# A change to a kernel

A Trainium2 kernel in raw Bass. Each change is traced through the code before it is run; then its result is given, and at the end why.

## The inputs

From the reference program:

~~~python
kernel_name = 'mk_xattn_ffn_d4_seqx_r8_d59ff1'
~~~

The reference program's inputs, by name, type and shape:

~~~text
x: float32 [4, 256, 128]
ctx_1024: float32 [4, 64, 128]
fside_SxS2_0: float32 [256, 64]
mask_BxS_bf1: bool [4, 256]
L0_xattn_Wq: float32 [128, 128]
L0_xattn_Wk: float32 [128, 128]
L0_xattn_Wv: float32 [128, 128]
L0_xattn_Wo: float32 [128, 128]
L0_ffn_Wr: float32 [128, 8]
L0_ffn_W1: float32 [8, 128, 512]
L0_ffn_W2: float32 [8, 512, 128]
L1_xattn_fm_w: float32 [8, 8]
L1_xattn_fm_b: float32 [8]
L1_xattn_fc_w: float32 [128, 256]
L1_xattn_fc_b: float32 [128]
L1_ffn_gate_w: float32 [16, 128]
L1_ffn_Wg: float32 [16, 512, 128]
L1_ffn_Wu: float32 [16, 512, 128]
L1_ffn_Wd: float32 [16, 128, 512]
L1_ffn_Sg: float32 [256, 128]
L1_ffn_Su: float32 [256, 128]
L1_ffn_Sd: float32 [128, 256]
L2_xattn_W_q: float32 [128, 128]
L2_xattn_W_k: float32 [128, 128]
L2_xattn_W_v: float32 [128, 128]
L2_xattn_W_o: float32 [128, 128]
L2_ffn_Wr: float32 [128, 16]
L2_ffn_Wg: float32 [16, 128, 64]
L2_ffn_Wu: float32 [16, 128, 64]
L2_ffn_Wd: float32 [16, 64, 128]
L2_ffn_Sg: float32 [128, 128]
L2_ffn_Su: float32 [128, 128]
L2_ffn_Sd: float32 [128, 128]
L3_xattn_Wq: float32 [16, 128, 64]
L3_xattn_Wk: float32 [16, 128, 64]
L3_xattn_Wv: float32 [16, 128, 64]
L3_xattn_Wo: float32 [1024, 128]
L3_ffn_router_w: float32 [8, 128]
L3_ffn_gate_w: float32 [8, 352, 128]
L3_ffn_up_w: float32 [8, 352, 128]
L3_ffn_down_w: float32 [8, 128, 352]
~~~

## The kernel

This version passes the check below. Parts that the changes do not touch are left out, as marked.

~~~python
import math
from contextlib import ExitStack
import concourse.bass as bass
from concourse import mybir
ALU = mybir.AluOpType
ACT = mybir.ActivationFunctionType
AX = mybir.AxisListType
F32 = mybir.dt.float32
BF16 = mybir.dt.bfloat16
I32 = mybir.dt.int32
U8 = mybir.dt.uint8
P = 128
D = 128
TOK = 1024
T = TOK // P
B = 4
KEYS = 64
BK = B * KEYS
H = 16
PAIRS = H // 2
HALF = TOK // 2
EPS = 1e-5
# ... lines 23 to 35 left out
def build(nc, x_in, ctxT, fside, qmask, aw0, aw1, fmT, fmb, fcb, aw2, aw3,
          wr0, wr1, wr2, wr3, fw0, fw1, fw2, fw3, sh1, sh2, out):
    with ExitStack() as ctx:
# ... lines 39 to 41 left out
        def S(name):
            if name not in sems:
                sems[name] = ctx.enter_context(nc.semaphore(name.replace(" ", "_")))
            return sems[name]
        bank = [ctx.enter_context(nc.psum_tensor(f"bank{i}", [P, 512], F32)) for i in range(8)]
# ... lines 47 to 50 left out
        mv = sb("mv", [P, T, 2])
        ve = sb("ve", [P, T])
        rstd = sb("rstd", [P, T])
        neghalf = sb("neghalf", [P, T])
# ... lines 55 to 66 left out
        zero_bf = sb("zero_bf", [P, 512], BF16)
# ... lines 68 to 87 left out
        projT = sb("projT", [P, 2, BK])
# ... lines 89 to 96 left out
        PT = sb("PT", [P, 2, 2, 512])
# ... lines 98 to 100 left out
        wqT = sb("wqT", [P, D])
        ones2 = sb("ones2", [P, 2, 32])
        table_try = sb("table_try", [P, 1])
# ... lines 104 to 107 left out
        xbT2 = wring[:, 3, 1024:1536].rearrange("p (j q) -> p j q", j=2)
        qT2 = PT[:, 0, 0, :].rearrange("p (j q) -> p j q", j=2)
        rd2 = PT[:, 0, 1, :].rearrange("p (j q) -> p j q", j=2)
        ob2 = PT[:, 1, 0, :].rearrange("p (j q) -> p j q", j=2)
        kb1 = A_flat[:, 2048:4096].rearrange("p (c b j k) -> p c b j k", c=2, b=B, j=4)
        bias4 = sb("bias4", [P, 4])
        kT3 = kblk[:, 1, :].rearrange("p (i n) -> p i n", i=4)
        A3 = A[:, :, :, :].rearrange("p b (q c s) k -> p q s c b k", q=4, c=2)
        qf1 = kblk[:, 0, :].rearrange("p (j c q) -> p j c q", j=2, c=2)
# ... lines 117 to 122 left out
        mx1 = sb("mx1", [P, 2, 4, 32])
        less = sb("less", [P, 2, 2, KEYS])
        ones1 = sb("ones1", [P, 2, 16])
        vb1 = wring[:, 3, 0:1024].rearrange("p (b c s n) -> p b c s n", b=B, c=PAIRS, s=2)
        vb2 = wring[:, 2, 0:1024].rearrange("p (b j r n) -> p b j r n", b=B, j=4, r=2)
        pe2 = [v[:, :, :, :].rearrange("p j h k -> p (j h k)").rearrange("p (i n) -> p i n", i=4) for v in (lg, pr)]
# ... lines 129 to 156 left out
        eo = sb("eo", [P, 3, P])
# ... lines 158 to 191 left out
        ysum = lg[:, :, :, :].rearrange("p j h k -> p (j h k)").rearrange("p (c t d) -> p c t d", c=2, t=T)
# ... lines 193 to 235 left out
            return wring[:, slot, 0:W_COLS[layer]]
        LOADS = [[0, 0, 0, 0], [2, 2, 2, 2], [6, 6, 6, 6]]
# ... lines 238 to 243 stand in the diff
        last_ln = N_SUB
        @block.sync
        def _(sp):
            x_t = x_in.rearrange("(t p) d -> p t d", p=P)
            sp.dma_start(x[:, 0:4, :], x_t[:, 0:4, :]).then_inc(S("x_in"), 16)
            sp.dma_start(x[:, 4:8, :], x_t[:, 4:8, :]).then_inc(S("x_back"), 16)
# ... lines 250 to 252 left out
            for i, w in enumerate((wr0, wr1, wr2, wr3)):
# ... lines 254 to 331 left out
        def _(pool):
            step = [0]
            def chain(ins):
                ins.then_inc(S("pool_step"), 1)
                step[0] += 1
                pool.wait_ge(S("pool_step"), step[0])
# ... lines 338 to 347 left out
            def later_constants():
# ... lines 349 to 367 left out
                for r in range(2):
                    for half in range(2):
                        c0 = 16 * r + 8 * half
# ... lines 371 to 385 left out
                chain(pool.iota(kstep[:, :, :], pattern=[[0, DIGITS], [1, 8]], base=0, channel_multiplier=0))
                chain(pool.tensor_copy(ident_bf[:, :], ident[:, :]))
# ... lines 388 to 396 stand in the diff
                if layer:
                    pool.wait_ge(S("x_down"), 32)
                    pool.memset(wring[:, 3, 0:1024], 0.0).then_inc(S("vclear"), 1)
                    pool.wait_ge(S("vclear"), EARLIER["vclear"][layer] + 1)
# ... lines 401 to 403 left out
                pool.memset(v[64:128, :, :, 1, n:n + 1], 1.0).then_inc(S("vclear"), 1)
                pool.wait_ge(S("vclear"), EARLIER["vclear"][layer] + 1)
            def experts0():
# ... lines 407 to 413 left out
                def scatter(p, k):
                    pool.wait_ge(S("eo"), 5 * p + k + 1)
# ... lines 416 to 489 left out
        def _(pe):
# ... lines 491 to 523 left out
            def values3():
                def proj(c):
# ... lines 526 to 540 left out
            def values3_first():
# ... lines 542 to 545 left out
                proj, out = values3()
# ... lines 547 to 551 left out
            def values3_beside(i):
                proj, out = values3()
# ... lines 554 to 557 left out
            def keys3():
                def proj(c):
                    if c >= 2:
                        pe.wait_ge(S("projT"), 20 + c - 1)
                    pe.matmul(bank[3 + c % 2][:, 0:BK], aw3_sb[:, 1, c, :], ctx_sb[:, :], start=True, stop=True).then_inc(S("proj"), 1)
                def out(c):
                    q = c // 2
                    if c == 2:
                        pe.wait_ge(S("projT"), 16 + 4)
                    if c % 2 == 0 and q >= 2:
                        pe.wait_ge(S("a_sb"), 22 + 2 * (q - 1))
                    pe.wait_ge(S("projT"), 20 + c + 1)
                    for s in range(2):
                        rows3 = slice(64 * s, 64 * s + 64)
                        mm = pe.matmul(bank[((5, 6), (7, 0))[q % 2][s]][:, (c % 2) * BK:(c % 2 + 1) * BK], aw3_sb[rows3, 0, c, :],
                                       kT3[rows3, c % 4, :], start=True, stop=True)
                        if c % 2:
                            mm.then_inc(S("kmm"), 1)
                proj(0)
                proj(1)
                for c in range(8):
                    out(c)
                    if c + 2 < 8:
                        proj(c + 2)
            def attention(layer):
                nd = ND[layer]
                G0 = {0: 0, 3: 8}[layer]
                if layer == 3:
                    keep_busy(5, 3)
# ... lines 587 to 601 left out
                def turn(g, j):
                    if layer == 3:
                        pe.wait_ge(S("pnorm"), g - G0 + 1)
                    else:
                        pe.wait_ge(S("at_p"), g + 3)
                    for half in range(2):
                        pe.wait_ge(S("at_ptc"), 2 * g + 3 + half)
                        for q in range(4):
                            c = 4 * half + q
                            mm = pe.transpose(bank[4 + half][:, q * P:(q + 1) * P],
                                              pr[:, j, 2 * c:2 * c + 2, :].rearrange("p h k -> p (h k)"), ident[:, :])
                        mm.then_inc(S("at_pt"), 1)
                def values(g, j, b):
                    pe.wait_ge(S("at_res"), g + 1)
                    for half in range(2):
                        pe.wait_ge(S("at_ptc"), 2 * g + 5 + half)
                        for q in range(4):
                            c = 4 * half + q
                            lhs = PT[:, j, half, q * P:(q + 1) * P]
                            if layer == 3:
                                mm = pe.matmul(bank[6 + j][:, 0:D], lhs, VP3[:, b, c, :], start=(c == 0), stop=(c == PAIRS - 1))
                            else:
                                n = 2 * (nd + 1)
                                mm = pe.matmul(bank[6 + j][:, c * n:(c + 1) * n], lhs,
                                               vview(layer)[:, b, c].rearrange("p s n -> p (s n)"), start=True, stop=True)
                    mm.then_inc(S("at_o"), 1)
# ... lines 628 to 637 left out
                for t in range(-2, T + 1):
# ... lines 639 to 646 left out
                    if 0 <= t - back < T:
                        turn(G0 + t - back, (t - back) % 2)
# ... lines 649 to 652 left out
                    if 0 <= t - back < T:
                        values(G0 + t - back, (t - back) % 2, (t - back) // 2)
# ... lines 655 to 662 stand in the diff
                def query(b):
                    if b:
                        pe.wait_ge(S("mxT1"), b)
                    for k in range(2):
                        pe.wait_ge(S("xb2"), 2 * b + k + 1)
                        mm = pe.transpose(bank[4][:, k * P:(k + 1) * P], xb1[:, b % 2, k, :], ident[:, :])
                    mm.then_inc(S("xT2_mm"), 1)
                def features(b):
                    pe.wait_ge(S("xbT2"), b + 1)
                    for c in range(2):
# ... lines 673 to 690 stand in the diff
                        mm = pe.transpose(bank[4][:, k * P:(k + 1) * P], mx1[:, k].rearrange("p i g -> p (i g)"), ident[:, :])
                    mm.then_inc(S("mxT1_mm"), 1)
                def scores(b):
                    pe.wait_ge(S("mxT1"), b + 1)
                    for r in range(2):
                        for i in range(4):
                            if r == 0 and b >= 1:
                                pe.wait_ge(S("exp2"), 4 * (b - 1) + i + 1)
                            rows = slice(32 * i, 32 * i + 32)
                            pe.matmul(bank[i][:, r * 256:(r + 1) * 256],
                                      kb1[rows, r, b, 2 * (i % 2):2 * (i % 2) + 2, :].rearrange("p j k -> p (j k)"),
                                      qf1[rows, b % 2, r, :], start=True, stop=False)
                        for i in range(4):
                            rows = slice(32 * i, 32 * i + 32)
                            mm = pe.matmul(bank[i][:, r * 256:(r + 1) * 256], less[rows, r].rearrange("p s k -> p (s k)"),
# ... lines 706 to 723 stand in the diff
                    for k in range(2):
                        y = bank[7][:, k * D:(k + 1) * D]
                        for c in range(2):
                            pe.matmul(y, ob1[b % 2][:, c, k * P:(k + 1) * P], aw1_sb[:, c, :], start=(c == 0), stop=False)
# ... lines 728 to 746 stand in the diff
                        turn_max(b + 2)
# ... lines 748 to 764 stand in the diff
                        for i in range(4):
                            if r == 0 and b >= 1:
                                pe.wait_ge(S("exp2"), 16 + 4 * (b - 1) + i + 1)
                            rows = slice(32 * i, 32 * i + 32)
                            mm = pe.matmul(bank[i][:, r * 256:(r + 1) * 256], kb2[rows, b, r, :, :].rearrange("p s k -> p (s k)"),
# ... lines 770 to 808 stand in the diff
                    pe.wait_ge(S("f_xn"), T * layer + t + 1)
# ... lines 810 to 824 left out
            def search(layer):
# ... lines 826 to 841 left out
                keep_busy(10, 0)
# ... lines 843 to 848 stand in the diff
            def add_out(layer):
# ... lines 850 to 855 left out
            def gated_steps(layer, steps, q0, wg, wu, wd, src, flag):
# ... lines 857 to 864 left out
                def down(s):
                    m, n, k = steps[s]
                    pe.wait_ge(S(f"h{layer}"), q0 + (s + CREDIT + 1))
                    mm = pe.matmul(bank[6 + n][:, :], wd(m)[0:k, :], hh[0:k, s % 2, :], start=False, stop=flag and s >= ns - 1,
                                   skip_group_check=True)
# ... lines 870 to 935 left out
            def experts2():
# ... lines 937 to 945 left out
                def down(q, wd):
                    pe.wait_ge(S("h2"), q + (CREDIT + 1))
                    pe.matmul(bank[6 + q % 2][:, :], wd, hh[:, q % 2, :], start=False, stop=False,
                              skip_group_check=True).then_inc(S("down2"), 1)
# ... lines 950 to 1142 left out
        def _(act):
            def copy(dst, src):
                return act.activation(dst, src, ACT.Copy)
            def keys0(half, groups):
                for i in groups:
                    act.wait_ge(S("kmm"), 4 * half + i + 1)
                    copy(A[:, 2 * half:2 * half + 2, 4 * i:4 * i + 4, :],
                         bank[4 + i][:, :].rearrange("p (b j k) -> p b j k", b=2, j=4)).then_inc(S("a_sb"), 1)
            def values0():
                act.wait_ge(S("vclear"), 1)
                act.wait_ge(S("vproj"), 1)
                v = vview(0)
                src = bank[3][:, :].rearrange("p (b c s n) -> p b c s n", b=B, c=PAIRS, s=2)
                for s in range(2):
                    copy(v[64 * s:64 * s + 64, :, :, s, 0:ND[0]], src[64 * s:64 * s + 64, :, :, s, :]).then_inc(S("v_sb"), 1)
            def prep(layer):
                nd = ND[layer]
                if layer == 2:
                    act.wait_ge(S("attn_done"), 2)
                    act.wait_ge(S("proj"), 11 + 1)
                    for r in range(2):
                        for s in range(2):
                            act.activation(kb2[:, :, r, s, :], bank[0][:, 0:BK].rearrange("p (b k) -> p b k", b=B), ACT.Copy,
                                           scale=hm4[:, 2 * r + s:2 * r + s + 1]).then_inc(S("projT"), 1)
# ... lines 1167 to 1179 stand in the diff
                    act.wait_ge(S("vclear"), 1 + 1)
                    act.wait_ge(S("vbias"), B)
                    for b in range(B):
                        src = kblk[:, b // 2, (b % 2) * 512:(b % 2) * 512 + 256].rearrange("p (c s n) -> p c s n", c=PAIRS, s=2)
                        for s in range(2):
                            act.activation(vb1[64 * s:64 * s + 64, b, :, s, :], src[64 * s:64 * s + 64, :, s, :],
                                           ACT.Exp).then_inc(S("v_sb"), 1)
            def keys1():
                act.wait_ge(S("bias_col"), 1)
                for c in range(2):
                    act.wait_ge(S("proj"), 1 + c + 1)
                    for j in range(4):
                        act.activation(kb1[:, c, :, j, :], bank[6 + c][:, 0:BK].rearrange("p (b k) -> p b k", b=B), ACT.Exp,
                                       bias=bias4[:, j:j + 1]).then_inc(S("projT"), 1)
            def values3():
                def proj_out(c):
                    act.wait_ge(S("proj"), 3 + c + 1)
                    if c >= 2:
                        act.wait_ge(S("kmm"), 8 + 2 * (c - 1))
                    copy(projT[:, c % 2, :], bank[c % 2][:, 0:BK]).then_inc(S("projT"), 1)
                proj_out(0)
                for c in range(8):
                    if c + 1 < 8:
                        proj_out(c + 1)
                    act.wait_ge(S("kmm"), 8 + 2 * c + 2)
                    for s in range(2):
# ... lines 1206 to 1216 stand in the diff
                def x_out(g, j):
                    act.wait_ge(S("at_s"), g + 1)
                    act.wait_ge(S("at_xT"), g + 3)
                    copy(xaT[:, j, :], bank[2 * j][:, 0:P]).then_inc(S("at_xTc"), 1)
                def exp(g, j):
                    act.wait_ge(S("at_lg"), g + 3)
                    act.wait_ge(S("at_pt"), 2 * g + 2)
                    act.activation(pr[:, j], lg[:, j], ACT.Exp, scale=(1.0 if layer == 0 else SCALE[layer])).then_inc(S("at_p"), 1)
                def turned(g, j):
                    act.wait_ge(S("at_o"), g + 1)
                    for half in range(2):
                        act.wait_ge(S("at_pt"), 2 * g + 5 + half)
                        copy(PT[:, j, half, :], bank[4 + half][:, :]).then_inc(S("at_ptc"), 1)
                def out_turned(g, j):
# ... lines 1231 to 1233 left out
                    copy(onT[:, j, 0:n], bank[6 + j][:, 0:n]).then_inc(S("at_otc"), 1)
# ... lines 1235 to 1248 left out
            def attention1():
                def turned(b):
                    act.wait_ge(S("xT2_mm"), b + 1)
                    copy(xbT1[:, b % 2, :], bank[4][:, 0:256]).then_inc(S("xbT2"), 1)
                def features(b):
                    act.wait_ge(S("q2_mm"), b + 1)
                    act.activation(qf1[:, b % 2, :, :], bank[5][:, :].rearrange("p (c q) -> p c q", c=2), ACT.Exp,
                                   bias=bias_col[:, 0:1]).then_inc(S("qT2"), 1)
                def turned_max(b):
                    act.wait_ge(S("mxT1_mm"), b + 1)
                    copy(mxT1[:, b % 2, :], bank[4][:, 0:256]).then_inc(S("mxT1"), 1)
# ... lines 1260 to 1266 stand in the diff
                turned_max(0)
                for b in range(B):
                    if b + 1 < B:
                        turned(b + 1)
                    exp(b, 0)
                    exp(b, 1)
                    if b + 1 < B:
                        features(b + 1)
                    exp(b, 2)
                    exp(b, 3)
# ... lines 1277 to 1297 stand in the diff
                    copy(xnT[:, c * 512:(c + 1) * 512], bank[c][:, :]).then_inc(S("f_xTc"), 1)
                if layer < 3:
                    act.wait_ge(S("r_shift"), layer + 1)
                    act.activation(rl[:, 0:NP[layer]], rp[:, 0:NP[layer]], ACT.Exp).then_inc(S("r_exp"), 1)
# ... lines 1302 to 1305 left out
            def experts0():
# ... lines 1307 to 1310 left out
                def turned_in(p, i):
# ... lines 1312 to 1315 left out
                    copy(xgT0[:, p % 2, 3 * P * i:3 * P * i + n], bank[2 + i][:, 0:n]).then_inc(S("x_Tc"), 1)
# ... lines 1317 to 1413 left out
        def _(dve):
            step = [0]
            def chain(ins):
                ins.then_inc(S("dve_step"), 1)
                step[0] += 1
                dve.wait_ge(S("dve_step"), step[0])
            def tile_stats(t):
                chain(dve.bn_stats(st6[:, t, :], x[:, t, :]))
                chain(dve.bn_aggr(mv[:, t, :], st6[:, t, :]))
            def half_stats(h):
                for t in range(4 * h, 4 * h + 4):
                    dve.bn_stats(st6[:, t, :], x[:, t, :]).then_inc(S("dve_step"), 1)
                step[0] += 4
                dve.wait_ge(S("dve_step"), step[0])
                for t in range(4 * h, 4 * h + 4):
                    dve.bn_aggr(mv[:, t, :], st6[:, t, :]).then_inc(S("dve_step"), 1)
                step[0] += 4
                dve.wait_ge(S("dve_step"), step[0])
            def variances(n):
# ... lines 1433 to 1439 stand in the diff
                for half in range(2):
                    dve.tensor_tensor(
# ... lines 1442 to 1444 left out
            def keys0():
                for i in range(2, 4):
                    dve.wait_ge(S("kmm"), i + 1)
                    dve.tensor_copy(A[:, 0:2, 4 * i:4 * i + 4, :], bank[4 + i][:, :].rearrange("p (b j k) -> p b j k", b=2, j=4)
                                    ).then_inc(S("kblk"), 1)
            def setup():
# ... lines 1451 to 1480 left out
                both = hm8[0:96, 0:12].rearrange("p (q b) -> p q b", b=6)
                pair_block = of_block[:, :].rearrange("p (q b) -> p q b", b=5)
# ... lines 1483 to 1494 stand in the diff
                    dve.wait_ge(S("vproj"), 1 + b + 1)
                    src = bank[2 + b][:, 0:256].rearrange("p (h s e) -> p h s e", h=H, s=2)
                    dst = kblk[:, b // 2, (b % 2) * 512:(b % 2) * 512 + 256].rearrange("p (h s e) -> p h s e", h=H, s=2)
                    bb = fmb_all[:, :].unsqueeze(1).broadcast_to([P, H, 8])
                    dve.tensor_tensor(dst[:, :, 0, :], src[:, :, 0, :], bb, ALU.add)
                    dve.tensor_tensor(dst[:, :, 1, :], src[:, :, 1, :], bb, ALU.subtract).then_inc(S("vbias"), 1)
            def attention(layer):
# ... lines 1502 to 1532 left out
                def den(g, j):
# ... lines 1534 to 1555 left out
                for t in range(-2, T + 2):
# ... lines 1557 to 1560 left out
                    if layer == 3:
                        if 0 <= t < T:
                            den(G0 + t, t % 2)
# ... lines 1564 to 1571 left out
                        residual(G0 + t - 2, t % 2, t - 2)
                    if t >= 2:
# ... lines 1574 to 1580 stand in the diff
                            dve.wait_ge(S("xT2_mm"), b - 1)
                        dve.tensor_scalar(xb1[:, b % 2, k, :], x[:, t, :], mv[:, t, 0:1], rstd[:, t:t + 1], ALU.subtract,
                                          ALU.mult).then_inc(S("xb2"), 1)
                def maxima(b):
                    for k in range(2):
                        dve.wait_ge(S("s1_mm"), 4 * b + 2 * k + 2)
                        for g in range(2):
                            if b and k + g == 0:
                                dve.wait_ge(S("mxT1_mm"), b)
                            dve.tensor_reduce(mx1[:, k, 2 * g:2 * g + 2, 0:4].rearrange("p i (c s) -> p i c s", c=2),
# ... lines 1591 to 1599 stand in the diff
                def residual(b):
                    dve.wait_ge(S("y2_mm"), b + 1)
# ... lines 1602 to 1623 stand in the diff
                            dve.wait_ge(S("xT2_mm"), 4 + b - 1)
                        dve.tensor_scalar(xb2[:, b % 2, k, :], x[:, t, :], mv[:, t, 0:1], rstd[:, t:t + 1], ALU.subtract,
                                          ALU.mult).then_inc(S("xb2"), 1)
                def clip(b):
                    for h in range(2):
                        dve.wait_ge(S("exp2"), 16 + 4 * b + 2 * h + 2)
# ... lines 1630 to 1638 stand in the diff
                def residual(b):
                    dve.wait_ge(S("y2_mm"), 4 + b + 1)
                    for k in range(2):
                        t = 2 * b + k
                        dve.scalar_tensor_tensor(out=x[:, t, :], in0=bank[7][:, k * D:(k + 1) * D], scalar=qm[:, t:t + 1], in1=x[:, t, :],
                                                 op0=ALU.mult, op1=ALU.add).then_inc(S("res2"), 1)
                def batch_stats(b):
                    dve.wait_ge(S("res2"), 8 + 2 * b + 2)
                    for t in range(2 * b, 2 * b + 2):
# ... lines 1648 to 1653 stand in the diff
                        residual(b - 1)
                    if b + 2 < B:
                        norm_x(b + 2)
                    norm_out(b)
                    if b >= 1:
                        batch_stats(b - 1)
                residual(B - 1)
                batch_stats(B - 1)
            def ev(t, layer):
                return t[:, 0:NP[layer]].rearrange("p (t e) -> p t e", t=T)
            def onehot_of_max(layer, src, dst):
                e = E[layer]
                chain(dve.tensor_reduce(rm[:, :], src, AX.X, ALU.max))
# ... lines 1667 to 1755 left out
            def places():
# ... lines 1757 to 1778 left out
                for h in range(2):
                    tiles = slice(4 * h, 4 * h + 4)
# ... lines 1781 to 1861 left out
            def experts0():
                def gate(k, p, rows, e, src, last=True):
                    dst = eo0[rows, 5 * (p % 2) + k, :]
                    ins = dve.tensor_scalar(dst, src[rows, :], gathered0(rows, 5 * p + k, slice(D + e, D + e + 1)), None, ALU.mult)
                    if last:
                        ins.then_inc(S("eo"), 1)
                for e in range(8):
# ... lines 1869 to 1873 left out
                    if e % 2 == 0:
# ... lines 1875 to 1877 left out
                        gate(0, p, slice(0, P), e, bank[4][:, 0:P])
                        gate(1, p, slice(0, P), e, bank[4][:, P:2 * P])
                        continue
                    dve.wait_ge(S("y0_T"), 2 * p + 2)
                    gate(2, p, slice(0, 64), e - 1, bank[5][:, 0:P], last=False)
                    gate(2, p, slice(64, P), e, bank[5][:, 0:P])
# ... lines 1884 to 1895 stand in the diff
                    if e >= 2:
# ... lines 1897 to 1899 left out
                def finish(e):
# ... lines 1901 to 1903 left out
                    dve.tensor_copy(eo[:, e % 3, :], bank[7][:, 0:D]).then_inc(S("eo"), 1)
# ... lines 1905 to 1914 left out
            def experts3():
# ... lines 1916 to 1923 left out
                def finish(b):
                    dve.wait_ge(S("x_down"), 48 + b + 1)
                    dve.tensor_tensor(yrows[:, b, :], bank[7][:, 0:D], slots[:, b, P:2 * P], ALU.add).then_inc(S("eo"), 1)
# ... lines 1927 to 1931 left out
            def add_out(layer):
                for c in range(2):
# ... lines 1934 to 1937 left out
                    half_stats(c)
# ... lines 1939 to 1944 left out
            for h, landed in enumerate(("x_in", "x_back")):
                dve.wait_ge(S(landed), 16)
# ... lines 1947 to 1960 stand in the diff
                if layer in route_layers():
                    variances(2 * layer + 1)
# ... lines 1963 to 1966 left out
                    if layer < 3:
# ... lines 1968 to 1974 stand in the diff
    import concourse.bacc as _bacc
# ... lines 1976 to 1984 left out
    def down3(w, rows=128):
        return w.reshape(w.shape[0], -1, rows, 128).transpose(0, 2, 1, 3)
# ... lines 1987 to 2026 left out
~~~

## The check

Each version is built for the chip and then run in the instruction-level simulator with its race detector on. The run must end, and the outputs must be finite and agree with the reference within bounds. A version can fail by a data race, a semaphore race, a deadlock, NaN or inf, wrong values, a read of memory that it has not written, or a refusal by the build. The simulator fills memory that was never written with NaN and refuses most reads of bytes that still belong to an earlier tile.

## Change 1, to the kernel above

~~~diff
--- before.py
+++ after.py
@@ -238,6 +238,9 @@
         def done_value(layer, u):
             return 2 * u + 6
         EARLIER = {"vclear": [0, 1, 2]}
+        BY_HALVES = (2, 4)
+        def ln_count(n, h=0):
+            return n + sum(m < n for m in BY_HALVES) + h + 1
         def route_layers():
             return [i for i in range(4) if 2 * i + 1 < N_SUB]
         attn_layers = [i for i in range(4) if 2 * i < N_SUB]
@@ -388,9 +391,11 @@
                 pool.iota(pair_id, pattern=[[2, 8], [1, 2], [0, 64]], base=0, channel_multiplier=0,
                           allow_small_or_imprecise_dtypes=True).then_inc(S("const"), 1)
             def rsqrt(n):
-                pool.wait_ge(S("ln_var"), n + 1)
-                pool.tensor_tensor(out=rstd[:, :], in0=ve[:, :], in1=neghalf[:, :], op=ALU.pow).then_inc(S("ln_rstd"), 1)
-                pool.wait_ge(S("ln_rstd"), n + 1)
+                for h in range(2 if n in BY_HALVES else 1):
+                    tiles = slice(4 * h, 4 * h + 4) if n in BY_HALVES else slice(0, T)
+                    pool.wait_ge(S("ln_var"), ln_count(n, h))
+                    pool.tensor_tensor(out=rstd[:, tiles], in0=ve[:, tiles], in1=neghalf[:, tiles], op=ALU.pow).then_inc(S("ln_rstd"), 1)
+                    pool.wait_ge(S("ln_rstd"), ln_count(n, h))
             def clear_values(layer):
                 n = ND[layer]
                 v = vview(layer)
@@ -655,8 +660,8 @@
                     if layer != 3 and t >= 1:
                         project(G0 + t - 1, (t - 1) % 2)
             def attention1():
-                pe.wait_ge(S("y_in1"), 32)
-                keep_busy(11, 7)
+                pe.wait_ge(S("y_in0"), 32)
+                keep_busy(16, 7)
                 pe.wait_ge(S("projT"), 8)
                 pe.wait_ge(S("v_sb"), 2 + 8)
                 pe.wait_ge(S("less"), 1)
@@ -673,18 +678,17 @@
                         mm = pe.matmul(bank[5][:, c * 256:(c + 1) * 256], fm2[:, c].rearrange("p h s e -> p (h s e)"), xbT1[:, b % 2, :],
                                        start=True, stop=True)
                     mm.then_inc(S("q2_mm"), 1)
-                def row_scores(b):
+                def row_scores(b, k):
                     pe.wait_ge(S("qT2"), b + 1)
-                    for k in range(2):
-                        for c in range(2):
-                            for g in range(2):
-                                if k and c == 0:
-                                    pe.wait_ge(S("mx1"), 4 * b + g + 1)
-                                half = slice(64 * g, 64 * g + 64)
-                                mm = pe.matmul(bank[4 + g][:, c * 256:(c + 1) * 256], qf1[half, b % 2, c, k * P:(k + 1) * P],
-                                               kb1[half, c, b, :, :].rearrange("p j k -> p (j k)"), start=True, stop=True)
-                                if c == 1:
-                                    mm.then_inc(S("s1_mm"), 1)
+                    for c in range(2):
+                        for g in range(2):
+                            if k and c == 0:
+                                pe.wait_ge(S("mx1"), 4 * b + g + 1)
+                            half = slice(64 * g, 64 * g + 64)
+                            mm = pe.matmul(bank[4 + g][:, c * 256:(c + 1) * 256], qf1[half, b % 2, c, k * P:(k + 1) * P],
+                                           kb1[half, c, b, :, :].rearrange("p j k -> p (j k)"), start=True, stop=True)
+                            if c == 1:
+                                mm.then_inc(S("s1_mm"), 1)
                 def turn_max(b):
                     pe.wait_ge(S("mx1"), 4 * b + 4)
                     for k in range(2):
@@ -706,18 +710,23 @@
                                            mxT1[rows, b % 2, :], start=False, stop=True)
                             if r == 1:
                                 mm.then_inc(S("s2_mm"), 1)
+                def sums(b):
+                    if b >= 1:
+                        pe.wait_ge(S("res2"), 2 * b)
+                    for c in range(2):
+                        for i in range(4):
+                            if c == 0:
+                                pe.wait_ge(S("exp2"), 4 * b + i + 1)
+                            mm = pe.matmul(bank[7][32 * i:32 * i + 32, c * 256:(c + 1) * 256], ones1[:, :, :].rearrange("p s n -> p (s n)"),
+                                           pe2[b % 2][:, i, c * 256:(c + 1) * 256], start=True, stop=True, skip_group_check=True)
+                    mm.then_inc(S("o2_mm"), 1)
                 def values(b):
                     if b >= 1:
                         pe.wait_ge(S("ob2"), b)
-                        pe.wait_ge(S("res2"), 2 * b)
-                    for dst, den in ((bank[6], False), (bank[7], True)):
-                        for c in range(2):
-                            for i in range(4):
-                                if not den and c == 0:
-                                    pe.wait_ge(S("exp2"), 4 * b + i + 1)
-                                w = ones1[:, :, :] if den else vb1[:, b, 4 * c + i]
-                                mm = pe.matmul(dst[32 * i:32 * i + 32, c * 256:(c + 1) * 256], w.rearrange("p s n -> p (s n)"),
-                                               pe2[b % 2][:, i, c * 256:(c + 1) * 256], start=True, stop=True, skip_group_check=True)
+                    for c in range(2):
+                        for i in range(4):
+                            mm = pe.matmul(bank[6][32 * i:32 * i + 32, c * 256:(c + 1) * 256], vb1[:, b, 4 * c + i].rearrange("p s n -> p (s n)"),
+                                           pe2[b % 2][:, i, c * 256:(c + 1) * 256], start=True, stop=True, skip_group_check=True)
                     mm.then_inc(S("o2_mm"), 1)
                 def project(b):
                     pe.wait_ge(S("ob2"), b + 1)
@@ -728,19 +737,30 @@
                         mm = pe.matmul(y, ones_row[:, :], fcb_row[:, :], start=False, stop=True)
                     mm.then_inc(S("y2_mm"), 1)
                 query(0)
+                keep_busy(2, 6)
                 features(0)
-                row_scores(0)
+                keep_busy(4, 6)
+                row_scores(0, 0)
+                keep_busy(3, 6)
+                row_scores(0, 1)
+                keep_busy(5, 6)
                 turn_max(0)
+                keep_busy(2, 6)
                 for b in range(-1, B):
                     if b + 2 < B:
                         query(b + 2)
                     if b + 1 < B:
                         scores(b + 1)
+                    if b + 2 < B:
+                        features(b + 2)
                     if b >= 0:
                         project(b)
                     if b + 2 < B:
-                        features(b + 2)
-                        row_scores(b + 2)
+                        row_scores(b + 2, 0)
+                    if b + 1 < B:
+                        sums(b + 1)
+                    if b + 2 < B:
+                        row_scores(b + 2, 1)
                     if b + 1 < B:
                         values(b + 1)
                     if b + 2 < B:
@@ -748,17 +768,19 @@
             def attention2():
                 pe.wait_ge(S("wqT"), 1)
                 keys3()
-                def query(b):
+                def turn(b):
+                    if b >= 1:
+                        pe.wait_ge(S("xbT2"), 4 + b)
                     for k in range(2):
                         pe.wait_ge(S("xb2"), 8 + 2 * b + k + 1)
-                        if k == 0 and b >= 1:
-                            pe.wait_ge(S("xbT2"), 4 + b)
                         mm = pe.transpose(bank[4][:, k * P:(k + 1) * P], xb2[:, b % 2, k, :], ident[:, :])
                     mm.then_inc(S("xT2_mm"), 1)
+                def queries(b):
                     pe.wait_ge(S("xbT2"), 4 + b + 1)
                     if b >= 1:
                         pe.wait_ge(S("qT2"), 4 + b)
-                    pe.matmul(bank[5][:, 0:256], wqT[:, :], xbT2[:, b % 2, :], start=True, stop=True).then_inc(S("q2_mm"), 1)
+                    pe.matmul(bank[5][:, 0:256], wqT[:, :], xbT2[:, b % 2, :], start=True, stop=True
+                              ).then_inc(S("q2_mm"), 1)
                 def scores(b):
                     pe.wait_ge(S("qT2"), 4 + b + 1)
                     for r in range(2):
@@ -770,39 +792,53 @@
                                            qT2[rows, b % 2, :], start=True, stop=True)
                             if r == 1:
                                 mm.then_inc(S("s2_mm"), 1)
-                def values(b):
+                def sums(b):
                     pe.wait_ge(S("clip2"), 2 * b + 2)
                     if b >= 1:
+                        pe.wait_ge(S("res2"), 8 + 2 * b)
+                    for r in range(2):
+                        for j in range(4):
+                            mm = pe.matmul(bank[7][32 * j:32 * j + 32, 0:256], ones2[:, r, :], pe2[b % 2][:, j, r * 256:(r + 1) * 256],
+                                           start=(r == 0), stop=(r == 1), skip_group_check=True)
+                    mm.then_inc(S("o2_mm"), 1)
+                def values(b):
+                    if b >= 1:
                         pe.wait_ge(S("ob2"), 4 + b)
-                    for c0, den in ((0, False), (256, True)):
-                        for r in range(2):
-                            for j in range(4):
-                                w = ones2[:, r, :] if den else vb2[:, b, j, r, :]
-                                mm = pe.matmul(bank[6][32 * j:32 * j + 32, c0:c0 + 256], w, pe2[b % 2][:, j, r * 256:(r + 1) * 256],
-                                               start=(r == 0), stop=(r == 1), skip_group_check=True)
+                    for r in range(2):
+                        for j in range(4):
+                            mm = pe.matmul(bank[6][32 * j:32 * j + 32, 0:256], vb2[:, b, j, r, :], pe2[b % 2][:, j, r * 256:(r + 1) * 256],
+                                           start=(r == 0), stop=(r == 1), skip_group_check=True)
                     mm.then_inc(S("o2_mm"), 1)
                 def project(b):
                     pe.wait_ge(S("ob2"), 4 + b + 1)
-                    if b >= 1:
-                        pe.wait_ge(S("res2"), 8 + 2 * b)
                     for k in range(2):
                         mm = pe.matmul(bank[7][:, k * D:(k + 1) * D], ob2[:, b % 2, k * P:(k + 1) * P], aw2_sb[:, 3, :],
                                        start=True, stop=True)
                     mm.then_inc(S("y2_mm"), 1)
                 pe.wait_ge(S("projT"), 16 + 4)
                 pe.wait_ge(S("a_sb"), 22 + 8)
-                pe.wait_ge(S("x_back"), 48)
-                keep_busy(14, 7)
-                query(0)
+                pe.wait_ge(S("x_in"), 48)
+                keep_busy(8, 6)
+                turn(0)
+                keep_half(4)
+                queries(0)
+                keep_half(4)
+                turn(1)
                 scores(0)
-                query(1)
+                queries(1)
                 pe.wait_ge(S("v2"), 4)
+                keep_half(10)
                 for b in range(B):
                     if b + 1 < B:
                         scores(b + 1)
+                    if b + 2 < B:
+                        turn(b + 2)
+                    if b == 0:
+                        keep_half(6)
+                    sums(b)
                     values(b)
                     if b + 2 < B:
-                        query(b + 2)
+                        queries(b + 2)
                     project(b)
             def normed(layer):
                 for t in range(T):
@@ -843,6 +879,9 @@
             def keep_busy(n, free):
                 for _ in range(n):
                     pe.matmul(bank[free][:, :], zero_bf[:, 0:P], zero_bf[:, :], start=True, stop=True)
+            def keep_half(n):
+                for _ in range(n):
+                    pe.matmul(bank[6][:, 0:256], zero_bf[:, 0:P], zero_bf[:, 0:256], start=True, stop=True)
             def open_sums():
                 for c in range(2):
                     pe.matmul(bank[6 + c][:, :], zero_bf[:, 0:P], zero_bf[:, :], start=True, stop=False, skip_group_check=True)
@@ -1167,13 +1206,6 @@
                     act.wait_ge(S("wqT_mm"), 1)
                     copy(wqT[:, :], bank[2][:, 0:D]).then_inc(S("wqT"), 1)
                     keys3()
-                    act.wait_ge(S("vclear"), 2 + 1)
-                    act.wait_ge(S("vproj"), 5 + 1)
-                    src = bank[1][:, :].rearrange("p (b j r s n) -> p b j r s n", b=B, j=4, r=2, s=2)
-                    for r in range(2):
-                        for half in range(2):
-                            rows, c0 = slice(64 * half, 64 * half + 64), 16 * r + 8 * half
-                            copy(vb2[rows, :, :, r, c0:c0 + 8], src[rows, :, :, r, half, :]).then_inc(S("v2"), 1)
                 elif layer == 0:
                     keys0(0, range(2))
                 elif layer == 1:
@@ -1206,11 +1238,23 @@
                         half = slice(64 * s, 64 * s + 64)
                         copy(VP3[half, :, c, :], bank[2 + 4 * s + c % 2][half, :].rearrange("p (b n) -> p b n", b=B)).then_inc(S("a_sb"), 1)
             def keys3():
-                for q in range(4):
+                def proj_out(c):
+                    act.wait_ge(S("proj"), 12 + c + 1)
+                    if c >= 4:
+                        act.wait_ge(S("kmm"), 24 + 2 * ((c - 4) // 2) + 2)
+                    copy(kT3[:, c % 4, :], bank[3 + c % 2][:, 0:BK]).then_inc(S("projT"), 1)
+                def keys_out(q):
                     act.wait_ge(S("kmm"), 24 + 2 * q + 2)
                     for s in range(2):
                         copy(A3[:, q, s], bank[((5, 6), (7, 0))[q % 2][s]][:, :].rearrange("p (c b k) -> p c b k", c=2, b=B)
                              ).then_inc(S("a_sb"), 1)
+                for c in range(4):
+                    proj_out(c)
+                for q in range(4):
+                    keys_out(q)
+                    if 2 * q + 5 < 8:
+                        proj_out(2 * q + 4)
+                        proj_out(2 * q + 5)
             def attention(layer):
                 nd = ND[layer]
                 G0 = {0: 0, 3: 8}[layer]
@@ -1260,7 +1304,7 @@
                 def exp(b, i):
                     act.wait_ge(S("s2_mm"), 4 * b + i + 1)
                     if b >= 2 and i == 0:
-                        act.wait_ge(S("o2_mm"), b - 1)
+                        act.wait_ge(S("o2_mm"), 2 * b - 2)
                     act.activation(pe2[b % 2][:, i, :], bank[i][:, :], ACT.Exp, scale=SCALE[1]).then_inc(S("exp2"), 1)
                 turned(0)
                 features(0)
@@ -1277,21 +1321,31 @@
                     if b + 1 < B:
                         turned_max(b + 1)
             def attention2():
-                def query(b):
+                def turned(b):
                     act.wait_ge(S("xT2_mm"), 4 + b + 1)
                     copy(xbT2[:, b % 2, :], bank[4][:, 0:256]).then_inc(S("xbT2"), 1)
+                def queries(b):
                     act.wait_ge(S("q2_mm"), 4 + b + 1)
                     copy(qT2[:, b % 2, :], bank[5][:, 0:256]).then_inc(S("qT2"), 1)
-                query(0)
-                query(1)
-                for b in range(B):
+                def exps(b):
                     if b >= 2:
-                        act.wait_ge(S("o2_mm"), 4 + b - 1)
+                        act.wait_ge(S("o2_mm"), 8 + 2 * b - 2)
                     for i in range(4):
                         act.wait_ge(S("s2_mm"), 16 + 4 * b + i + 1)
                         act.activation(pe2[b % 2][:, i, :], bank[i][:, :], ACT.Exp, scale=SCALE[2]).then_inc(S("exp2"), 1)
+                act.activation(table_try[:, :], neghalf[:, 0:1], ACT.Exp)
+                turned(0)
+                queries(0)
+                turned(1)
+                exps(0)
+                queries(1)
+                for b in range(B):
                     if b + 2 < B:
-                        query(b + 2)
+                        turned(b + 2)
+                    if b + 1 < B:
+                        exps(b + 1)
+                    if b + 2 < B:
+                        queries(b + 2)
             def normed(layer):
                 for c in range(2):
                     act.wait_ge(S("f_xT"), 2 * layer + c + 1)
@@ -1433,7 +1487,10 @@
                 dve.tensor_scalar(ve[:, :], mv[:, :, 1], EPS, None, ALU.add).then_inc(S("ln_var"), 1)
                 if n == 0:
                     mask_keys0()
-                dve.wait_ge(S("ln_rstd"), n + 1)
+                dve.wait_ge(S("ln_rstd"), ln_count(n))
+            def half_variances(h):
+                tiles = slice(4 * h, 4 * h + 4)
+                dve.tensor_scalar(ve[:, tiles], mv[:, tiles, 1], EPS, None, ALU.add).then_inc(S("ln_var"), 1)
             def mask_keys0():
                 dve.wait_ge(S("proj"), 1)
                 dve.wait_ge(S("hm4"), 1)
@@ -1483,12 +1540,14 @@
                 dve.tensor_copy(pair_block[:, :, 0:2], both[:, :, 0:2])
                 dve.tensor_tensor(pair_block[:, :, 2:3], both[:, :, 2:3], both[:, :, 3:4], ALU.add)
                 dve.tensor_copy(pair_block[:, :, 3:5], both[:, :, 4:6])
-            def keys3():
-                for c in range(8):
-                    dve.wait_ge(S("proj"), 12 + c + 1)
-                    if c >= 4:
-                        dve.wait_ge(S("kmm"), 24 + 2 * ((c - 4) // 2) + 2)
-                    dve.tensor_copy(kT3[:, c % 4, :], bank[3 + c % 2][:, 0:BK]).then_inc(S("projT"), 1)
+            def values2():
+                dve.wait_ge(S("vclear"), 2 + 1)
+                dve.wait_ge(S("vproj"), 5 + 1)
+                src = bank[1][:, :].rearrange("p (b j r s n) -> p b j r s n", b=B, j=4, r=2, s=2)
+                for r in range(2):
+                    for half in range(2):
+                        rows, c0 = slice(64 * half, 64 * half + 64), 16 * r + 8 * half
+                        dve.tensor_copy(vb2[rows, :, :, r, c0:c0 + 8], src[rows, :, :, r, half, :]).then_inc(S("v2"), 1)
             def value_bias():
                 dve.wait_ge(S("attn_done"), 1)
                 for b in range(B):
@@ -1574,7 +1633,12 @@
                         dve.wait_ge(S("at_res"), G0 + t - 1 + CREDIT)
                         tile_stats(t - 2)
             def attention1():
+                def second_half():
+                    half_stats(1)
+                    half_variances(1)
                 def norm_x(b):
+                    if b in (0, 2):
+                        dve.wait_ge(S("ln_rstd"), ln_count(2, b // 2))
                     for k in range(2):
                         t = 2 * b + k
                         if b >= 2 and k == 0:
@@ -1591,9 +1655,10 @@
                                               bank[4 + g][:, :].rearrange("p (c i s k) -> p i c s k", c=2, i=2, s=2),
                                               AX.X, ALU.max).then_inc(S("mx1"), 1)
                 def norm_out(b):
-                    dve.wait_ge(S("o2_mm"), b + 1)
+                    dve.wait_ge(S("o2_mm"), 2 * b + 1)
                     dve.reciprocal(rd1, bank[7][:, :].rearrange("p (c q) -> p c q", c=2)).then_inc(S("rd2"), 1)
                     dve.wait_ge(S("rd2"), b + 1)
+                    dve.wait_ge(S("o2_mm"), 2 * b + 2)
                     if b >= 2:
                         dve.wait_ge(S("y2_mm"), b - 1)
                     dve.tensor_tensor(ob1[b % 2], bank[6][:, :].rearrange("p (c q) -> p c q", c=2), rd1, ALU.mult).then_inc(S("ob2"), 1)
@@ -1602,22 +1667,29 @@
                     for k in range(2):
                         t = 2 * b + k
                         dve.tensor_tensor(x[:, t, :], bank[7][:, k * D:(k + 1) * D], x[:, t, :], ALU.add).then_inc(S("res2"), 1)
+                def batch_stats(b):
+                    dve.wait_ge(S("res2"), 2 * b + 2)
+                    for t in range(2 * b, 2 * b + 2):
+                        tile_stats(t)
                 norm_x(0)
                 norm_x(1)
+                second_half()
                 maxima(0)
                 for b in range(B):
                     if b + 1 < B:
                         maxima(b + 1)
+                    if b >= 1:
+                        batch_stats(b - 1)
                     if b + 2 < B:
                         norm_x(b + 2)
                     norm_out(b)
                     residual(b)
-                    dve.wait_ge(S("res2"), 2 * b + 2)
-                    for t in range(2 * b, 2 * b + 2):
-                        tile_stats(t)
+                batch_stats(B - 1)
             def attention2():
                 lo, hi = math.exp(-CLIP), math.exp(CLIP)
                 def norm_x(b):
+                    if b in (0, 2):
+                        dve.wait_ge(S("ln_rstd"), ln_count(4, b // 2))
                     for k in range(2):
                         t = 2 * b + k
                         if b >= 2 and k == 0:
@@ -1630,9 +1702,10 @@
                         dve.tensor_scalar(pe2[b % 2][:, 2 * h:2 * h + 2, :], pe2[b % 2][:, 2 * h:2 * h + 2, :], hi, lo, ALU.min,
                                           ALU.max).then_inc(S("clip2"), 1)
                 def norm_out(b):
-                    dve.wait_ge(S("o2_mm"), 4 + b + 1)
-                    dve.reciprocal(rd2[:, b % 2, :], bank[6][:, 256:512]).then_inc(S("rd2"), 1)
+                    dve.wait_ge(S("o2_mm"), 8 + 2 * b + 1)
+                    dve.reciprocal(rd2[:, b % 2, :], bank[7][:, 0:256]).then_inc(S("rd2"), 1)
                     dve.wait_ge(S("rd2"), 4 + b + 1)
+                    dve.wait_ge(S("o2_mm"), 8 + 2 * b + 2)
                     if b >= 2:
                         dve.wait_ge(S("y2_mm"), 4 + b - 1)
                     dve.tensor_tensor(ob2[:, b % 2, :], bank[6][:, 0:256], rd2[:, b % 2, :], ALU.mult).then_inc(S("ob2"), 1)
@@ -1648,6 +1721,8 @@
                         tile_stats(t)
                 norm_x(0)
                 norm_x(1)
+                half_stats(1)
+                half_variances(1)
                 for b in range(B):
                     clip(b)
                     if b >= 1:
@@ -1884,12 +1959,14 @@
                     gate(3, p, slice(0, P), e, bank[5][:, P:2 * P])
                     gate(4, p, slice(0, P), e, bank[5][:, 2 * P:3 * P])
                 dve.wait_ge(S("eo"), 20)
-            def add_choices():
-                for h in range(2):
-                    dve.wait_ge(S(f"y_in{h}"), 32)
-                    for c in range(2):
-                        chain(dve.tensor_tensor(x[:, 4 * h:4 * h + 4, :], ysum[:, c, 4 * h:4 * h + 4, :], x[:, 4 * h:4 * h + 4, :], ALU.add))
-                    half_stats(h)
+            def add_choices(h):
+                dve.wait_ge(S(f"y_in{h}"), 32)
+                for c in range(2):
+                    chain(dve.tensor_tensor(x[:, 4 * h:4 * h + 4, :], ysum[:, c, 4 * h:4 * h + 4, :], x[:, 4 * h:4 * h + 4, :], ALU.add))
+            def add_outputs1(h):
+                dve.wait_ge(S(("x_in", "x_back")[h]), 48)
+                half = slice(4 * h, 4 * h + 4)
+                chain(dve.tensor_tensor(x[:, half, :], x[:, half, :], ysum[:, 0, half, :], ALU.add))
             def experts1():
                 def hidden(e):
                     dve.wait_ge(S("x_sg"), e + 1)
@@ -1947,14 +2024,16 @@
                 half_stats(h)
             for layer in range(4):
                 if layer in attn_layers:
-                    if layer == 2:
-                        keys3()
-                        for h, landed in enumerate(("x_in", "x_back")):
-                            dve.wait_ge(S(landed), 48)
-                            half = slice(4 * h, 4 * h + 4)
-                            chain(dve.tensor_tensor(x[:, half, :], x[:, half, :], ysum[:, 0, half, :], ALU.add))
-                            half_stats(h)
-                    variances(2 * layer)
+                    if layer in (1, 2):
+                        if layer == 2:
+                            values2()
+                        add_half = add_choices if layer == 1 else add_outputs1
+                        add_half(0)
+                        half_stats(0)
+                        half_variances(0)
+                        add_half(1)
+                    else:
+                        variances(2 * layer)
                     attention2() if layer == 2 else attention1() if layer == 1 else attention(layer)
                     dve.sem_inc(S("attn_done"), 1)
                     dve.sem_inc(S("banks_free_a"), 1)
@@ -1968,7 +2047,6 @@
                         dve.sem_inc(S("banks_free"), 1)
                     if layer == 0:
                         value_bias()
-                        add_choices()
         return
 def kernel(**inputs):
     import numpy as _np
~~~

### Trace

1. Hunks in order, no judgement.
 - `ln_count` renumbers ln_var and ln_rstd; `rsqrt` on Pool runs twice for n = 2 and 4.
 - PE attention1: waits y_in0, 16 fillers on bank 7, fillers on bank 6, `row_scores` split by k, `features` earlier, `values` split into `sums` (bank 7) and `values` (bank 6), each incrementing o2_mm.
 - PE attention2: `query` split into `turn` (bank 4) and `queries` (bank 5); denominators go to bank 7; `keep_half` fills bank 6; x_in replaces x_back.
 - ACT: the vb2 copies leave `prep(2)`; `keys3` takes the kT3 copies; attention2 is reordered, with a `table_try` Exp.
 - DVE: half variances, `values2` (bank 1 to vb2), new o2_mm counts, later `batch_stats`, halves of the adds.

2. ln_count by hand: n=0 gives 1, n=1 gives 2, n=2 gives 3 and 4, n=3 gives 5, n=4 gives 6 and 7, n=5 gives 8. DVE increments ln_var once per `variances` and once per `half_variances`, so its counts run 1, 2, 3, 4, 5, 6, 7, 8, in the order in which Pool waits. `variances(3)` waits for ln_rstd 5. All agree.

3. Can Pool starve inside the two-part rsqrt(2)? It waits for ln_var 4, from `second_half`, which follows `add_half(1)`, `norm_x(0)` and `norm_x(1)`. Those need y_in1 and ln_rstd 3; the first rsqrt trip gives the latter. Formerly Pool also stayed in rsqrt(2) until y_in1 had been consumed, so no new dependence on later Pool work arises there. Layer 2 has the same form with x_back and ln_rstd 6, 7. Each half writes and reads its own columns of ve and rstd.

4. Is ysum overwritten too soon? ysum lies in lg, and `pe2[0]` is lg. `add_half(1)` is chained on DVE before attention begins, hence before `norm_x(0)` increments xb2, and the first Exp into pe2[0] depends on that. Both layers are closed by the chained add.

5. Attention1, PE trip b=-1: query(1), scores(0), features(1), row_scores(1,0), sums(0), row_scores(1,1), values(0), turn_max(1).
 - features(1) writes bank 5; its last reader is maxima(0), and turn_max(0) waited for mx1 4.
 - row_scores(1,0) writes banks 4 and 5 after qT2 2, which ACT posts after its bank 4 and bank 5 copies.
 - ACT does turned(1), exp(0,0), exp(0,1), features(1), exp(0,2), exp(0,3). PE has issued scores(0) and features(1) by then, so no cycle.
 - sums(0) needs exp2 1 to 4. row_scores(1,1) needs mx1 5 and 6, from maxima(1) with k=0, which needs s1_mm 6 from row_scores(1,0). The k=1 maxima needs s1_mm 8, after sums(0), and sums(0) does not need DVE. It advances.

6. Middle trip b=0: query(2) needs mxT1 2 and xb2 5, 6; norm_x(2) precedes norm_out(0) and needs xT2_mm 1 and ln_rstd 4. project(0) needs ob2 1, posted after the reciprocal read bank 7. sums(1) waits for res2 2, so residual(0) has left bank 7. values(1) waits for ob2 1, so bank 6 has been read. DVE meets maxima(2) only after residual(0), so sums(1) is released before row_scores(2,1). Last trips: sums(3) waits for res2 6, project(3) follows, and batch_stats(3) closes the loop with res2 8.

7. o2_mm: sums(b) makes 2b+1 and values(b) makes 2b+2. DVE waits for those; Exp at b=2 waits for 2, which is values(0) done. Layer 1 ends at 8; layer 2 uses 8+2b+1 and 8+2b+2, and `exps(2)` waits for 10, again values(0). One engine posts them all, and the Trainium skill's TensorE page says matmuls complete in program order. No alias of increments.

8. Fillers in attention1. Bank 6 is written after PE waited for projT 8, so keys1's reads of bank 6 are over, and values(0) is later. `keep_busy(16,7)` stands before the projT wait, behind y_in0 instead of y_in1. Could an older reader of bank 7 be open, such as ACT keys1? The call of keys1 and the DMA issues are left out. Both y_in loads follow the layer 0 scatters presumably, but the print does not prove it.

9. ACT keys3: copies 0 to 3 give projT 21 to 24. keys_out(0) waits for kmm 26, from out(1), which needs projT 22. Then proj_out(4) and proj_out(5) find kmm 26 and give 25, 26; PE's proj(4) needs 23 and proj(5) needs 24. out(4) needs a_sb 24 and projT 25, both posted. keys_out(1) needs kmm 28, then proj_out(6), proj_out(7); out(6) needs a_sb 26, posted by keys_out(1). keys_out(2) and (3) finish at kmm 30 and 32. kT3 slots are reused after kmm 26 and 28. No cycle.

10. values2 on DVE: PSUM bank 1 rows 0 to 63 and 64 to 127 copy to the same rows of vb2, legal for VectorE. It waits for vclear 3 and vproj 6, the waits that left ACT. Does PE's scores(0) overwrite bank 1 before it is read? The old order came through ACT's qT2. Now values2 precedes the chained adds and norm_x(0) on DVE, a strict FIFO, and scores(0) depends on xb2 9. Ordered. v2 4 still guards PE's reads of vb2.

11. Can values2 hang? DVE now needs vclear 3 before it can post ln_var 6. If Pool clears vb2 after rsqrt(4), that is a cycle. Pool's layer loop and the layer 2 clear are left out, as is PE's layer 2 vproj. This is the main open point.

12. Attention2 on PE: all keys3 banks are read by projT 28 and a_sb 30 before keep_busy on bank 6. turn(0) uses bank 4, queries(0) bank 5, turn(1) waits for xbT2 5, scores(0) for qT2 5, queries(1) for xbT2 6. ACT goes turned(0), queries(0), turned(1), exps(0), queries(1), matching. b=0: scores(1) needs qT2 6 and exp2 17 to 20; turn(2) needs xb2 13, from DVE after clip(0) and ln_rstd 7; sums(0) needs clip2 2; project(0) needs ob2 5. b=1: turn(3) needs norm_x(3), after clip(1) and residual(0), whose inputs exps(1) and project(0) are posted. sums(1) waits for res2 10 before it reuses bank 7. The last trip has no turn or queries.

13. Bank 7 sums: r=0 starts each quadrant, r=1 adds; one group per quadrant is open. keep_half ends before values(0) starts bank 6. xbT2[0] and qT2[0] are rewritten only after queries(0) and scores(0), by xT2_mm 7 and q2_mm 7.

14. `table_try` Exp reads neghalf, already consumed by Pool's rsqrt that ACT is transitively behind; its result feeds nothing here. batch_stats writes mv tiles only after their norm_x, and half_variances(1) read tiles 4 to 7 earlier on the same engine, with DVE's own `dve_step` wait in tile_stats between those reads and the write.

15. Weighing: no printed line fails. The riskiest new access is DVE's read of bank 1 against scores(0), closed by `pe.wait_ge(S("xb2"), 8 + 2 * b + k + 1)`. Remaining doubt, in order: a hang on vclear 3 and then a bank 7 conflict behind y_in0, both resting on unseen lines. The forecast is a pass.

Verdict before the run: it passes the check (chance of passing: 77 in 100).

### Result

The version failed with a data race.

~~~text
PsumBankConflict: PSUM bank conflict (core 0): PE WRITE(bank7) and the earlier DVE READ(bank7) both use PSUM bank 7, partitions 0-31, and nothing orders them: the earlier instruction is DVE instruction #471 and engine PE is only synchronized with DVE instructions through #470.
Prior Instruction I-5746 : DVE TensorCopy wait:S[sent0]>=272 out=[dt.float32@eo_set:[[384, 128], [1, 128]]] in=[dt.float32@bank7_set:[[512, 128], [1, 128]]]  update:S[eo]++1
Current Instruction I-2390 :  PE Matmult wait:S[projT]>=23 out=[dt.float32@bank7_set:[[512, 128], [1, 256]]] in=[dt.float32@kblk_set+1536:[[2048, 64], [1, 256]], dt.float32@wbig_set+6400:[[10240, 64], [1, 128]]] start_tensor_calc=True stop_tensor_calc=True tile_size=(64, 128) tile_position=(0, 0) 
~~~

## Trying a fix

The message sets PE's write of bank 7 in `keys3`, whose wait `projT` 23 marks `out(2)`, against DVE instruction #471, the copy of `bank[7][:, 0:D]` into `eo` that increments `eo`: a `finish` of `experts1`. PE knows DVE only through #470. Before the change DVE's own `keys3` posted `projT` 21 to 28, and DVE being in order, those counts came after that copy. The change gave the `kT3` copies to ACT, so `projT` no longer speaks for DVE. PE needs a DVE signal that proves that copy complete. `values2`, first on DVE in layer 2, posts `v2`, so `v2` 1 serves without undoing the move. Waiting before `out(0)` restores the old reach: projections 0 and 1 never waited for DVE, while every `out` did. ACT's `A3` copies then follow DVE too, through `kmm`.

~~~diff
--- before.py
+++ after.py
@@ -581,4 +581,5 @@
                 proj(0)
                 proj(1)
+                pe.wait_ge(S("v2"), 1)
                 for c in range(8):
                     out(c)
~~~

`v2` 1 comes from a DVE copy after #471, so bank 7 and the other key banks follow it. A hang is the new risk: `values2` waits for `vproj` 6 and `vclear` 3. PE already waits for `v2` 4 inside `attention2`, which posts no `vproj`, so that count comes earlier. Pool's clear rests on unseen lines but is unlikely to need `keys3`. A later fault in layer 2 may still have been hidden. A pass is the likelier outcome. Chance of passing: 77 in 100.

The patched version passed the check.

The run confirms that the `v2` wait orders the bank 7 read before the write. The patch was not run on a chip. It cures the fault and keeps the `kT3` copies on ACT. It orders more than the reported conflict needs: `out(0)` and `out(1)`, which do not write bank 7, now also wait for the first `values2` copy. The `if c == 2:` branch of `out` was another possible place; it was not run, and whether `out(0)` and `out(1)` need a DVE wait for their own banks rests on left-out lines. That Pool's clear does not need `keys3` was a guess at left-out lines.

## Why change 1 failed

The deciding rule is that accesses of two engines to one PSUM bank and the same 32-partition quadrant must be ordered; here PE's write has to follow DVE's read of the old contents. The message and the Trainium skill's PSUM page give it. In the passing kernel, the `projT` waits of PE protected the read because DVE ran `keys3()` after `experts1`. By that page an overlapping TensorE write and VectorE read of one bank and quadrant raises PSUM_COLLISION, and the read mostly gets wrong data.

On a chip. This was not run: with such an overlap the output could be wrong.

The trace in hindsight. Step 9 stopped short. It followed the `kT3` copies on ACT only for cycles and slot reuse and ended "No cycle", without asking what DVE's `projT` increments had also ordered. Step 12 has the same gap: "all keys3 banks are read by projT 28 and a_sb 30" concerns readers after `keys3`, not readers before it. Step 10 examined the order which the vb2 copies lost on ACT, but the reverse move of `keys3` off DVE got no such test.

The printed code showed the lost order: the removed DVE block with `.then_inc(S("projT"), 1)`, the index `(7, 0)` in PE `keys3`, and the `finish` that reads `bank[7][:, 0:D]`. Whether another wait of PE still covered that read rested on left-out lines; the message shows that none did. Step 15's "no printed line fails" was false. Its "riskiest new access", the bank 1 read, was also the wrong choice: the unordered pair was on bank 7. Step 8 put the bank 7 doubt at attention1, the wrong place. The hang feared in step 11 did not occur in the patched version, which passes.

To carry over. When copies that increment a semaphore move to another engine, list every earlier access on the old engine that a wait on that semaphore also ordered. For each one that conflicts with a later access of the waiting engine, in PSUM or in SBUF, check that some other order remains, and add a wait where none does.
